# A change to a kernel

A Trainium2 kernel in raw Bass. Each change is traced through the code before it is run; then its result is given, and at the end why.

## The inputs

From the reference program:

~~~python
kernel_name = 'mk_decoder_postln_d1_seqx_r4_98a34b'
~~~

The reference program's inputs, by name, type and shape:

~~~text
x: float32 [4, 512, 256]
ctx_1024: float32 [4, 512, 256]
L0_attn_w_in: float32 [128, 256]
L0_attn_w_out: float32 [256, 128]
L0_attn_w_gate: float32 [256, 256]
L0_attn_b_gate: float32 [256]
L0_attn_log_decay: float32 [64]
L0_attn_frequency: float32 [64]
L0_attn_coupling: float32 [4, 16, 16]
L0_attn_w_mlp1: float32 [1024, 256]
L0_attn_b_mlp1: float32 [1024]
L0_attn_w_mlp2: float32 [256, 1024]
L0_attn_b_mlp2: float32 [256]
L0_attn_ln1_g: float32 [256]
L0_attn_ln1_b: float32 [256]
L0_attn_ln2_g: float32 [256]
L0_attn_ln2_b: float32 [256]
L0_xattn_wq_w: float32 [256, 256]
L0_xattn_wq_b: float32 [256]
L0_xattn_wk_w: float32 [256, 256]
L0_xattn_wk_b: float32 [256]
L0_xattn_wv_w: float32 [256, 256]
L0_xattn_wv_b: float32 [256]
L0_xattn_wo_w: float32 [256, 256]
L0_xattn_wo_b: float32 [256]
L0_ffn_Wr: float32 [48, 256]
L0_ffn_W1: float32 [48, 4, 256, 256]
L0_ffn_b1: float32 [48, 4, 256]
L0_ffn_W2: float32 [48, 4, 256, 64]
L0_ffn_b2: float32 [48, 4, 64]
~~~

## The kernel

This version passes the check below. Parts that the changes do not touch are left out, as marked.

~~~python
from contextlib import ExitStack
import numpy as np
import concourse.bass as bass
from concourse import mybir
F32 = mybir.dt.float32
BF16 = mybir.dt.bfloat16
U32 = mybir.dt.uint32
I32 = mybir.dt.int32
ALU = mybir.AluOpType
ACT = mybir.ActivationFunctionType
AX = mybir.AxisListType
P = 128
B, T, D = 4, 512, 256
TT = T // P
KT = D // P
# ... lines 16 to 23 left out
NG = NH // GH
# ... lines 25 to 84 left out
    def now(self, b, k):
        return (b * self.per + (self.per + k)) * self.unit
    def before(self, b, k):
        return (b * self.per + k) * self.unit
def build(nc, x, ctx_in, w_in, w_gate, w_out, coupling, w_mlp1, w_mlp2, w_q, w_kv, w_o, w_r,
# ... lines 90 to 94 left out
    with stack:
# ... lines 96 to 99 left out
        def signal(name, per, unit=1):
            return Signal(sem(name), per, unit)
# ... lines 102 to 115 left out
        wkv_s = sb("wkv_s", [P, KT, 2 * D])
# ... lines 117 to 130 left out
        def carve(n):
            a = used[0]
            used[0] += n
            assert used[0] <= ARENA, used
            return A[:, a:a + n]
        wm1_s = carve(KT * MLP).rearrange("p (k n) -> p k n", k=KT)
        wm2_s = carve(MT * D).rearrange("p (k n) -> p k n", k=MT)
        xT2 = carve(KT * T).rearrange("p (k n) -> p k n", k=KT)
        xn = carve(TT * D).rearrange("p (t n) -> p t n", t=TT)
        wi_s = carve(KT * 256).rearrange("p (k n) -> p k n", k=KT)
        wg_s = carve(KT * D).rearrange("p (k n) -> p k n", k=KT)
        wc_s = carve(2 * D).rearrange("p (k n) -> p k n", k=2)
        wout_s = carve(2 * D).rearrange("p (k n) -> p k n", k=2)
        hid = carve(MT * T).rearrange("p (k n) -> p k n", k=MT)
        mlp_end = used[0]
        cb_s = carve(P)
        decay = carve(T)
        rot = carve(T)
        rot2 = carve(T)
        ysc = carve(T)
        yc = carve(T)
        ys = carve(T)
        xT1 = carve(KT * T).rearrange("p (k n) -> p k n", k=KT)
        gz = carve(TT * D).rearrange("p (t n) -> p t n", t=TT)
        hg = carve(TT * D).rearrange("p (t n) -> p t n", t=TT)
        ph_i = carve(C).bitcast(I32)
        ph = carve(C)
        ph_n = carve(C)
        ph_m = carve(C)
        mag = carve(1)
        xn1 = carve(TT * D).rearrange("p (t n) -> p t n", t=TT)
        used[0] = 0
        KTs = carve(NH * T // 2).bitcast(BF16).rearrange("p (h n) -> p h n", h=NH)
        QTs = carve(NH * T // 2).bitcast(BF16).rearrange("p (h n) -> p h n", h=NH)
        pbs = carve(2 * GH * T)
        pb = [pbs[:, n * GH * T:(n + 1) * GH * T].rearrange("p (h n) -> p h n", h=GH)
              for n in range(2)]
        oTs = carve(T)
        assert used[0] >= mlp_end
# ... lines 170 to 178 stand in the diff
        qr = over[:, NPC * KT * T // 2:NPC * KT * T // 2 + KT * T]\
            .rearrange("p (k n) -> p k n", k=KT)
        x2b = over[:, W1C:W1C + TT * D].rearrange("p (t n) -> p t n", t=TT)
        yr = Y[:, :, :].rearrange("p a d -> p (a d)")
        otok = yr[:, 1024:2048].rearrange("p (t n) -> p t n", t=TT)
        oT2 = yr[:, 2048:3072].rearrange("p (k n) -> p k n", k=KT)
        xs = yr[:, 3072:4096].rearrange("p (t n) -> p t n", t=TT)
        x2T = aT
        LGs = sb("LGs", [64, B, T])
        assert NPC * KT * T // 2 + KT * T <= W1C
        used[0] = 0
        slot = [ring_a[:, n, :] for n in range(3)] + [A[:, prepared:prepared + W1C + W2C]]
        slot += [carve(W1C + W2C) for _ in range(3)]
        assert used[0] <= prepared <= ARENA - W1C - W2C
        w1_of = [w[:, 0:W1C].rearrange("p (e k n) -> p e k n", e=2, k=KT) for w in slot]
        w2_of = [w[:, W1C:].rearrange("p (e s m k) -> p e s m k", e=2, s=S, m=M2 // P)
                 for w in slot]
        apart_sums = [slot[n][:, 0:B * TT * D].rearrange("p (a d) -> p a d", d=D)
                      for n in (RING - 1, 0)]
        x_flat = X[:, :, :].rearrange("p a d -> p (a d)")
        LG2 = yr[:, 0:1024]
        top_v = yr[:, 1024:1088]
        top_i = yr[:, 1088:1152].bitcast(U32)
        top_f = yr[:, 1152:1216]
        pick = yr[:, 1216:1280]
        sel_v = yr[:, 1280:1344]
        sel_i = yr[:, 1344:1408]
        far_v = yr[:, 1408:1472]
        far_i = yr[:, 1472:1536]
        tw = yr[0:32, 1536:1664]
        ti = yr[0:32, 1664:1792]
        smx = yr[:, 1792:1800]
        wcol = yr[:, 1800:1824]
        icol = yr[:, 1824:1848].bitcast(U32)
        jcol = yr[:, 1848:1872].bitcast(U32)
        icf = yr[:, 1872:1896]
        jcf = yr[:, 1896:1920]
# ... lines 216 to 222 left out
        flat = [m[:, :, :].rearrange("p k n -> p (k n)") for m in (wkv_s, wq_s, wo_s)] + [row]
# ... lines 224 to 227 left out
        xg = [reuse() for _ in range(RING)]
        xgT = x_flat[:, 3584:3840].rearrange("p (k n) -> p k n", k=KT)
        ye = [reuse() for _ in range(RING)]
        small = reuse()
        gidx = [small[:, n:n + 1].bitcast(U32) for n in range(RING)]
        sidx = [small[:, RING + n:RING + n + 1].bitcast(U32) for n in range(RING)]
        fstats = small[:, 128:128 + B * TT * 6].rearrange("p (a n) -> p a n", n=6)
        fmv = small[:, 32:32 + B * TT * 2].rearrange("p (a n) -> p a n", n=2)
        fve = small[:, 64:64 + B * TT]
        frstd = small[:, 80:80 + B * TT]
        fshift = small[:, 96:96 + B * TT]
        w_vec = sem("w_vec")
        w_in_s = sem("w_in_s")
        w_mix = sem("w_mix")
        w_gate_s = sem("w_gate_s")
        rows_in = sem("rows_in")
        w_mlp = sem("w_mlp")
        w_att = sem("w_att")
        consts = sem("consts")
        setup = sem("setup")
        trig = sem("trig")
        wc_mm = sem("wc_mm")
        x_in = signal("x_in", 1, 16)
        ln1 = signal("ln1", 2 * TT + TT)
        rs1 = signal("rs1", 2)
        xt1 = signal("xt1", 1)
        xe1 = signal("xe1", 2)
        beta = signal("beta", 2)
        rots = signal("rots", 5)
        gpre = signal("gpre", 1)
        gact = signal("gact", 1)
        yrot = signal("yrot", 2)
        hmm = signal("hmm", 1)
        hgs = signal("hgs", 1)
        res = signal("res", 3)
        ln2 = signal("ln2", 3 * TT)
        rs2 = signal("rs2", 2)
        xt2 = signal("xt2", 1)
        xe2 = signal("xe2", 2)
        m1 = signal("m1", MT)
        silu = signal("silu", MT)
        m2 = signal("m2", 1)
        ln3 = signal("ln3", 1 + 3 * TT)
        rs3 = signal("rs3", 2)
        c_in = signal("c_in", 1, 16)
        xs_in = signal("xs_in", 1, 16)
        xob = signal("xob", 1)
        xtp = signal("xtp", KT)
        xte = signal("xte", KT)
        kpr = signal("kpr", KT)
        qpr = signal("qpr", KT)
        ksa = signal("ksa", KT + 1)
        ksd = signal("ksd", KT + 1)
        qsa = signal("qsa", KT + 1)
        qsd = signal("qsd", KT + 1)
        k_out = signal("k_out", 1, 16)
        q_out = signal("q_out", 1, 16)
        kq_in = [signal(f"kq_in{g}", NRD, 16) for g in range(NG)]
        ones = sem("ones")
        vpr = signal("vpr", 2)
        vev = signal("vev", 2)
        smm = signal("smm", NG * NSH)
        mxs = signal("mxs", NG * NSH)
        mneg = signal("mneg", NG * 4)
        ntp = signal("ntp", NG * 2)
        nte = signal("nte", NG * 2)
        stm = signal("stm", NG * NSH)
        exq = signal("exq", NG * NSH)
        msk = signal("msk", NG * TT)
        pvs = signal("pvs", NG * TT)
        oev = signal("oev", NG)
        otp = signal("otp", NG)
        odv = signal("odv", NG * 2)
        o2t = signal("o2t", KT)
        o2e = signal("o2e", KT)
        omm = signal("omm", 2)
        ln4 = signal("ln4", 2 + 3 * TT)
        rs4 = signal("rs4", 2)
        x2t = signal("x2t", KT)
        x2e = signal("x2e", KT)
        lgm = signal("lgm", 1)
        lge = signal("lge", 1)
        x2o = signal("x2o", 2, 16)
        zsum = sem("zsum")
        b1_in = sem("b1_in")
# ... lines 313 to 355 left out
        ctx_v = ctx_in.rearrange("b (k p) t -> b p k t", p=P)
# ... lines 357 to 375 left out
                                        if not (first and ahead < 0 or last and ahead > 0))
                    do(b, g, j, prev, then, *steps)
        early = [(name, 0, k) for name in ("query_in", "key") for k in range(KT)]
        middle = [("split_k", 0, 0), ("query", 0, 0), ("query", 0, 1), ("split_q", 0, 0)]
        late = [(name, 0, k) for *_, name, k, ahead in IN_TIME if name == "value" and ahead > 0]
        finish = [(name, B - 1, k) for *_, name, k, ahead in IN_TIME if ahead < 0]
        block = stack.enter_context(nc.Block())
        @block.sync
        def _(sp):
            sp.sem_inc(x_in.s, 16)
            sp.dma_start(X[:, 0:TT, :], x_v[0]).then_inc(x_in.s, 16)
            sp.dma_start(wi_s, w_in.rearrange("(k p) n -> p k n", p=P)).then_inc(w_in_s, 16)
            sp.dma_start(wg_s, w_gate.rearrange("(k p) n -> p k n", p=P)).then_inc(w_gate_s, 16)
            sp.dma_start(wm1_s, w_mlp1.rearrange("(k p) n -> p k n", p=P)).then_inc(w_mlp, 16)
            sp.dma_start(wm2_s, w_mlp2.rearrange("(k p) n -> p k n", p=P)).then_inc(w_mlp, 16)
            with sp.Fori(1, B) as b:
                sp.wait_ge(x_in.s, x_in.before(b, 1))
                sp.dma_start(X[:, bass.ts(b, TT), :], x_v[b]).then_inc(x_in.s, 16)
            sp.dma_start(row[:, R_M2:RCOLS], rows[:, R_M2:].to_broadcast([P, RCOLS - R_M2]))\
                .then_inc(rows_in, 16)
            sp.dma_start(wkv_s[:], w_kv.rearrange("(k p) n -> p k n", p=P)).then_inc(w_att, 16)
            sp.dma_start(wq_s[:], w_q.rearrange("(k p) n -> p k n", p=P)).then_inc(w_att, 16)
            sp.dma_start(wo_s[:], w_o.rearrange("(k p) n -> p k n", p=P)).then_inc(w_att, 16)
            sp.dma_start(wr_s[:], w_r.rearrange("(k p) n -> p k n", p=P)).then_inc(w_att, 16)
            sp.wait_ge(x_in.s, x_in.now(B - 1, 1))
            sp.wait_ge(rows_in, 16)
            sp.wait_ge(w_mlp, 32)
            sp.wait_ge(w_att, 64)
            def weights(u, p, first=True, second=True):
                if first:
                    sp.dma_start(slot[u][:, 0:W1C], experts[p][:, 0:W1C])\
                        .then_inc(w1_ring[u].s, 16)
                if second:
                    sp.dma_start(slot[u][:, W1C:], experts[p][:, W1C:])\
                        .then_inc(w2_ring[u].s, 16)
            for u in (1, 2):
                weights(u, u)
            sp.wait_ge(consts, CONSTS)
            for a in range(1, 4):
                sp.dma_start(sums_all[a], wide(zrow[:], B * TT)).then_inc(zsum, 16)
            sp.sem_inc(c_in.s, 16)
            sp.sem_inc(xs_in.s, 16)
            sp.sem_inc(x2o.s, 32)
            sp.sem_inc(k_out.s, 16)
            sp.sem_inc(q_out.s, 16)
# ... lines 421 to 428 stand in the diff
            def split_out(b, query_first=True):
                for g in kq_in:
                    sp.wait_ge(g.s, g.before(b, NRD))
                for query in (query_first, not query_first):
                    if query:
                        sp.wait_ge(qsd.s, qsd.now(b, KT + 1))
                        sp.dma_start(pieces_v[1], qp).then_inc(q_out.s, 16)
                    else:
                        sp.wait_ge(ksd.s, ksd.now(b, KT + 1))
                        sp.dma_start(pieces_v[0], kp).then_inc(k_out.s, 16)
            def group_in(b, g):
                sp.wait_ge(stm.s, stm.before(b, (g + 1) * NSH))
                heads = slice(GH * g, GH * g + GH)
                at = GH * (g % 2)
                for n, (dst, runs) in enumerate(((KTs, K_RUNS), (QTs, Q_RUNS))):
                    first = 0
                    if g == 0:
                        landed = (k_out, q_out)[n]
                        sp.wait_ge(landed.s, landed.now(b, 1))
                    for c, step, count in runs:
                        part = pieces[n, c:c + (count if step else 1), g // 2]\
                            .rearrange("c (d h) t -> c d h t", d=HD)[:, :, at:at + GH, :]\
                            .rearrange("c d h t -> c d (h t)")
                        if not step:
                            part = part.to_broadcast([count, HD, GH * T])
                        sp.dma_start(dst[first:first + HD * count, heads, :]
                                     .rearrange("p h t -> p (h t)"), part).then_inc(kq_in[g].s, 16)
                        first += HD * count
            def outputs(b):
                sp.wait_ge(ln4.s, ln4.now(b, 2 + 3 * TT))
                sp.dma_start(x2_v[b], x2b).then_inc(x2o.s, 16)
                sp.dma_start(sums_v[0, b], x2b).then_inc(x2o.s, 16)
            sp.wait_ge(ln2.s, ln2.now(B - 1, 3 * TT))
# ... lines 462 to 467 stand in the diff
            for g in (0, 1):
                group_in(0, g)
            sp.wait_ge(m2.s, m2.now(B - 1, 1))
# ... lines 471 to 480 stand in the diff
                    outputs(b - 1)
                for g in (2, 3):
                    group_in(b + 1, g)
            weights(0, 0, second=False)
            sp.wait_ge(vpr.s, vpr.now(B - 1, 2))
            weights(3, 3)
            outputs(B - 2)
            outputs(B - 1)
            for g in w1_ring + w2_ring + b_ring:
                sp.sem_inc(g.s, 16)
            sp.wait_ge(lge.s, lge.now(B - 1, 1))
            sp.dma_start(b1_s, b1).then_inc(b1_in, 16)
            sp.wait_ge(x2o.s, x2o.now(B - 1, 2))
            sp.wait_ge(x2t.s, x2t.now(B - 1, KT))
            for u in range(RING):
                if u not in (1, 2, 3):
                    weights(u, u, first=(u > 0))
                sp.dma_start(b2_s[u], b2[u]).then_inc(b_ring[u].s, 16)
            weights(RING, NP - 1)
            def refill(r, ring):
                for u in ring:
                    sp.wait_ge(h1m.s, h1m.now((r - 1) * RING + u, 2))
                    weights(u, r * RING + u, second=False)
                    sp.wait_ge(y2m.s, y2m.now((r - 1) * RING + u, 1))
                    weights(u, r * RING + u, first=False)
                    sp.dma_start(b2_s[u], b2[r * RING + u]).then_inc(b_ring[u].s, 16)
            with sp.Fori(1, NP // RING - 1) as r:
                refill(r, range(RING))
            refill(NP // RING - 1, range(RING - 1))
            sp.wait_ge(y2m.s, y2m.now(NP - RING - 1, 1))
            sp.dma_start(b2_s[RING - 1], b2[NP - 1]).then_inc(b_ring[RING - 1].s, 16)
            sp.wait_ge(scattered[1], 16 * APART // 2)
            for b in range(B):
                tiles = slice(b * TT, (b + 1) * TT)
                sp.wait_ge(y2m.s, y2m.now(NP - RING + b, 1))
                sp.dma_start(apart_sums[0][:, tiles, :], sums_v[2, b]).then_inc(apart_in[b], 16)
                sp.wait_ge(h1m.s, h1m.now(NP - RING + b + 2, 2))
# ... lines 518 to 531 left out
        def _(pool):
            for g in (rs1, yrot, res, rs2, rs3):
                pool.sem_inc(g.s, g.per)
# ... lines 535 to 556 left out
            def root(norm, rs, b, k):
                pool.wait_ge(norm.s, norm.now(b, k))
                pool.sem_inc(pool_held, 1)
# ... lines 560 to 570 left out
            def ahead(b):
                xb, yb = X[:, bass.ts(b, TT), :], Y[:, bass.ts(b, TT), :]
                pool.wait_ge(ln2.s, ln2.now(b, 3 * TT))
                pool.sem_inc(pool_held, 1)
# ... lines 575 to 577 left out
                pool.sem_inc(pool_held, 1)
# ... lines 579 to 587 left out
            recurrence(0)
            with pool.Fori(0, B - 2) as b:
                recurrence(b + 1)
                root(ln3, rs3, b, 1 + 2 * TT)
            recurrence(B - 1, then=False)
            root(ln3, rs3, B - 2, 1 + 2 * TT)
            pool.wait_ge(hmm.s, hmm.now(B - 1, 1))
            pool.memset(Vb, 0.0).then_inc(vset, 1)
            pool.wait_ge(vset, 1)
            pool.memset(Vb[:, :, :, HD:HD + 1], 1.0).then_inc(vset, 1)
            pool.wait_ge(vset, 2)
            pool.wait_ge(m1.s, m1.now(B - 1, MT))
            for g in range(NG):
                if g == 2:
                    pool.wait_ge(m2.s, m2.now(B - 1, 1))
                pool.memset(KTs[SK:SX, GH * g:GH * g + GH, :], 1.0).then_inc(ones, 1)
            pool.wait_ge(ones, NG)
            root(ln3, rs3, B - 1, 1 + 2 * TT)
            pool.wait_ge(rs3.s, rs3.now(B - 1, 2))
            for g in (xob, msk, rs4):
                pool.sem_inc(g.s, g.per)
            def with_bias(b):
                xb = X[:, bass.ts(b, TT), :]
                pool.wait_ge(xs_in.s, xs_in.now(b, 1))
                pool.sem_inc(pool_held, 1)
                pool.tensor_tensor(xb, xb, wide(row[:, R_O:R_O + D], TT), ALU.add)\
                    .then_inc(xob.s, 1)
            def pool_slot(b, g, j, prev, then, *steps):
                pool.wait_ge(exq.s, exq.now(b, g * NSH + FIRST[j] + len(SHARED[j])))
                pool.sem_inc(pool_held, 1)
                pool.affine_select(out=pb[j % 2][:, :, 0:P], in_=pb[j % 2][:, :, 0:P],
                                   compare_op=ALU.is_ge, fill=0.0, base=0,
                                   pattern=[[0, GH], [1, P]], channel_multiplier=-1)\
                    .then_inc(msk.s, 1)
                for name, c, k in steps[0] + steps[1] + steps[2] + steps[3]:
                    if name == "bias":
                        with_bias(c)
# ... lines 625 to 631 stand in the diff
            for g in (gix, six):
                pool.sem_inc(g.s, g.per * g.unit)
            pool.wait_ge(lge.s, lge.now(B - 1, 1))
            pool.wait_ge(xtp.s, xtp.now(B - 1, KT))
            pool.memset(off[0:64, :], 0.0).then_inc(offs, 1)
            pool.memset(off[64:P, :], float(B * T)).then_inc(offs, 1)
            pool.memset(pair_of, 0.0).then_inc(offs, 1)
            pool.wait_ge(offs, 3)
            pool.affine_select(out=pair_of, in_=pair_of, compare_op=ALU.not_equal, fill=1.0, base=0,
                               pattern=[[-1, 2], [0, CAP]], channel_multiplier=1).then_inc(offs, 1)
            pool.wait_ge(topk, TOPK)
            pool.wait_ge(zsum, 48)
            pool.wait_ge(x2o.s, x2o.now(B - 1, 2))
            def gather(p, u, again=False):
                if again:
                    pool.wait_ge(xgt.s, xgt.now(p - RING, 1))
                    pool.sem_inc(pool_held, 1)
                pool.tensor_copy(gidx[u], icol[:, bass.ds(p, 1)]).then_inc(gix.s, 1)
                pool.wait_ge(gix.s, gix.now(p, 1))
                pool.sem_inc(pool_held, 1)
                pool.indirect_dma_start(
                    xg[u], None, x2_rows,
                    bass.IndirectOffsetOnAxis(ap=gidx[u], axis=0)).then_inc(gathered[u], 16)
            def rows_of(p, u):
                pool.tensor_copy(sidx[u % RING], jcol[:, bass.ds(p, 1)]).then_inc(six.s, 1)
            def scatter(p, u):
                pool.wait_ge(six.s, six.now(p, 1))
                pool.sem_inc(pool_held, 1)
                home, ahead = chain(p)
                if ahead > 0:
                    pool.wait_ge(scattered[home], 16 * ahead)
                pool.wait_ge(yws.s, p + 3)
                pool.sem_inc(pool_held, 1)
                pool.indirect_dma_start(
                    sums, bass.IndirectOffsetOnAxis(ap=sidx[u], axis=0), ye[u], None,
                    compute_op=ALU.add).then_inc(scattered[home], 16)
            for p in range(RING):
# ... lines 669 to 698 left out
        def _(dve):
            for g in (ln1, rots, gpre, hgs, ln2, ln3):
                dve.sem_inc(g.s, g.per)
# ... lines 702 to 706 left out
            def statistics(sig, src, first, b, k):
                tile = lambda t: src[:, first + t, :]
                dve.sem_inc(dve_held, 1)
# ... lines 710 to 712 left out
                dve.sem_inc(dve_held, 1)
# ... lines 714 to 808 left out
            with dve.Fori(0, B - 2) as b:
# ... lines 810 to 815 left out
            for g in (vev, ksd, qsd, mxs, mneg, odv, ln4):
                dve.sem_inc(g.s, g.per)
# ... lines 818 to 834 left out
            def dve_value(b, m):
                dve.wait_ge(vpr.s, vpr.now(b, m + 1))
# ... lines 837 to 889 left out
                                  X[:, bass.ds(b * TT + 2 * m, 2), :], ALU.add).then_inc(ln4.s, 1)
            def dve_stats(b, k):
                dve.wait_ge(ln4.s, ln4.now(b, 2))
                statistics(ln4, x2b, 0, b, 2)
            def dve_norm(b, k):
                norm(ln4, rs4, x2b, lambda t: x2b[:, t, :], 0, b)
            dve_steps = {"key": rest(ksa, ksd, kp, kr, V_K), "query": rest(qsa, qsd, qp, qr, V_Q),
                         "value": dve_value, "split_k": last_piece(ksa, ksd, kp, kr),
                         "split_q": last_piece(qsa, qsd, qp, qr), "output": dve_output,
                         "stats": dve_stats, "norm": dve_norm}
            def dve_do(steps):
                for name, c, k in steps:
                    if name in dve_steps:
                        dve_steps[name](c, k)
            def dve_slot(b, g, j, prev, then, *steps):
                shares = SCORED[j] if then is not None else ([], [], [])
                of = len(SHARED[j])
                half = len(shares[0]) * min(MID, of) // of
                maxima(then, shares[0][:half])
                dve_do(steps[0])
                maxima(then, shares[0][half:])
                if j == 0 and prev is not None:
                    divide(*prev)
                dve_do(steps[1])
                maxima(then, shares[1])
                dve_do(steps[2])
                maxima(then, shares[2])
                if j == 2 and then is not None:
                    negate(*then)
                dve_do(steps[3])
            spare_banks[:] = 2, 3
            dve_do(early + middle + late)
            ln_out(B - 1)
            spare_banks[:] = 5, 7
            for share in SCORED:
                for banks in share:
                    maxima((0, 0), banks)
# ... lines 927 to 933 stand in the diff
            dve_do(finish)
            for g in (hed, hbs, yws):
                dve.sem_inc(g.s, g.per)
            steps = [0]
            def then(ins):
                steps[0] += 1
                ins.then_inc(topk, 1)
                dve.wait_ge(topk, steps[0])
            dve.wait_ge(lge.s, lge.now(B - 1, 1))
            for a in range(2):
                then(dve.tensor_copy(LG2[64 * a:64 * a + 64, :].rearrange("p (b n) -> p b n", b=2),
                                     LGs[:, 2 * a:2 * a + 2, :]))
            for r in range(CAP // 8):
                v = top_v[:, 8 * r:8 * r + 8]
                then(dve.max(v, LG2))
                then(dve.max_index(top_i[:, 8 * r:8 * r + 8], v, LG2))
                if r + 1 < CAP // 8:
                    then(dve.match_replace(LG2, v, LG2, NEG))
            then(dve.tensor_copy(top_f, top_i))
            then(dve.tensor_scalar(top_f[64:P, :], top_f[64:P, :], float(B * T // 2), None,
                                   ALU.add))
            lo = slice(0, 64)
            then(dve.tensor_copy(far_v[lo, :], top_v[64:P, ::-1]))
            then(dve.tensor_copy(far_i[lo, :], top_f[64:P, ::-1]))
            then(dve.tensor_tensor(pick[lo, :], top_v[lo, :], far_v[lo, :], ALU.is_ge))
            then(dve.tensor_tensor(sel_v[lo, :], top_v[lo, :], far_v[lo, :], ALU.max))
            then(dve.tensor_tensor(sel_i[lo, :], top_f[lo, :], far_i[lo, :], ALU.subtract))
            then(dve.tensor_tensor(sel_i[lo, :], sel_i[lo, :], pick[lo, :], ALU.mult))
            then(dve.tensor_tensor(sel_i[lo, :], sel_i[lo, :], far_i[lo, :], ALU.add))
            then(dve.tensor_reduce(smx[lo, 0:1], sel_v[lo, :], AX.X, ALU.max))
            then(dve.tensor_scalar(smx[lo, 1:2], smx[lo, 0:1], -1.0, None, ALU.mult))
            shifted = steps[0]
            assert shifted == SHIFTED, shifted
            col_of = far_i[lo, :]
            then(dve.tensor_scalar(col_of, sel_i[lo, :], float(1 / P), 0.5 / P - 0.5, ALU.mult,
                                   ALU.add))
            then(dve.tensor_scalar(col_of, col_of, ROUND, None, ALU.add))
# ... lines 971 to 1024 left out
            with dve.Fori(1, NP // RING - 1) as r:
# ... lines 1026 to 1070 left out
        def _(act):
            for g in (xe1, gact, xe2, silu):
                act.sem_inc(g.s, g.per)
# ... lines 1074 to 1108 left out
            with act.Fori(0, B - 2) as b:
# ... lines 1110 to 1118 left out
            for g in (xte, ksa, qsa, nte, exq, oev, o2e, x2e, lge):
                act.sem_inc(g.s, g.per)
# ... lines 1121 to 1141 left out
            def minus_max(b, g):
                for m in range(2):
                    act.wait_ge(ntp.s, ntp.now(b, 2 * g + m + 1))
                    act.activation(QTs[SK:SX, GH * g + 2 * m:GH * g + 2 * m + 2, :],
                                   spare(m).bitcast(BF16)[SK:SX, :]
                                   .rearrange("p (h n) -> p h n", h=2), ACT.Copy)\
                        .then_inc(nte.s, 1)
# ... lines 1149 to 1157 left out
                        pb[j % 2][:, heads[0]:heads[-1] + 1, 0:w],
                        bank(exp_banks[(g * NSH + n) % 2])[:, 0:len(heads) * w]
                        .rearrange("p (h n) -> p h n", h=len(heads)),
                        ACT.Exp, scale=float(HD) ** -0.5).then_inc(exq.s, 1)
                    yield n - FIRST[j] + 1
            def group_out(b, g):
                act.wait_ge(otp.s, otp.now(b, g) if g > 0 else otp.before(b, NG))
                act.wait_ge(pvs.s, pvs.now(b, TT * (g + 1)))
                act.activation(oTs, bank(6), ACT.Copy).then_inc(oev.s, 1)
            act_steps = {"query_in": plain(xtp, xte, aT),
                         "key": first_piece(kpr, ksa, k_out, kp, V_K),
                         "query": first_piece(qpr, qsa, q_out, qp, V_Q),
                         "split_k": middle_piece(ksd, ksa, kp, kr),
                         "split_q": middle_piece(qsd, qsa, qp, qr),
                         "heads": plain(o2t, o2e, oT2), "turn": plain(x2t, x2e, x2T),
                         "logits": act_logits}
            def act_do(steps):
                for name, c, k in steps:
                    if name in act_steps:
                        act_steps[name](c, k)
            def act_slot(b, g, j, prev, then, *steps):
                if j == 0 and prev is not None:
                    group_out(*prev)
                for n in exponentials(b, g, j):
                    if n == min(MID, len(SHARED[j])):
                        act_do(steps[0])
                act_do(steps[1] + steps[2])
                if j == TT - 1 and then is not None:
                    minus_max(*then)
                act_do(steps[3])
            spare_banks[:] = 2, 3
            hidden(B - 1, range(4))
            act_do(early)
            hidden(B - 1, range(4, 6))
            act_do(middle)
            hidden(B - 1, range(6, MT))
            act_do(late)
# ... lines 1195 to 1201 stand in the diff
            act_do(finish)
            for g in (xge, hea, gel):
                act.sem_inc(g.s, g.per)
            act.wait_ge(topk, SHIFTED)
            act.activation(sel_v[0:64, :], sel_v[0:64, :], ACT.Exp, bias=smx[0:64, 1:2],
                           accum_out=smx[0:64, 2:3]).then_inc(wexp, 1)
            def tokens(p):
                act.wait_ge(xgt.s, xgt.now(p, 1))
                act.wait_ge(h1m.s, h1m.before(p, 2))
                act.activation(xgT.rearrange("p k n -> p (k n)"), bank(0)[:, 0:KT * P], ACT.Copy)\
                    .then_inc(xge.s, 1)
            def first_half(p):
                act.wait_ge(h1m.s, h1m.now(p, 1))
                act.wait_ge(htm.s, htm.before(p, 1))
                act.activation(HB[:, 0:512], bank(1), ACT.Copy).then_inc(hea.s, 1)
            def gelu(p):
                for a in range(2):
                    act.wait_ge(hbs.s, hbs.now(p, a + 1))
                    act.activation(hb[:, a * 512:(a + 1) * 512], hb[:, a * 512:(a + 1) * 512],
                                   ACT.Gelu).then_inc(gel.s, 1)
            tokens(0)
            first_half(0)
            tokens(1)
            gelu(0)
            with act.Fori(0, NP // RING - 1) as r:
                for u in range(RING):
                    p = r * RING + u
                    first_half(p + 1)
                    tokens(p + 2)
                    gelu(p + 1)
            for u in range(RING):
                p = NP - RING + u
                if p + 1 < NP:
                    first_half(p + 1)
                if p + 2 < NP:
                    tokens(p + 2)
                if p + 1 < NP:
# ... lines 1239 to 1253 left out
        def _(pe):
            for g in (xt1, beta, hmm, xt2, m1, m2):
                pe.sem_inc(g.s, g.per)
# ... lines 1257 to 1325 left out
            with pe.Fori(0, B - 2) as b:
                expand(b, range(MT))
                mix(b + 1)
                pe.wait_ge(gpre.s, gpre.now(b + 1, 1))
                shrink(b, range(TT))
                turn_1(b + 2)
                turn_2(b + 1)
                project(b + 2, ln3.now(b, 1))
            expand(B - 2, range(MT))
            mix(B - 1)
            pe.wait_ge(gpre.s, gpre.now(B - 1, 1))
            shrink(B - 2, range(TT))
            turn_2(B - 1)
            for g in (xtp, kpr, qpr, vpr, smm, ntp, stm, pvs, otp, o2t, omm, x2t, lgm):
                pe.sem_inc(g.s, g.per)
            pe.wait_ge(w_att, 16 * 4)
            read_by = {0: None, 1: None}
            def take(k, sig, value):
                if read_by[k % 2] is not None:
                    pe.wait_ge(*read_by[k % 2])
                read_by[k % 2] = (sig.s, value)
                return spare(k)
            def turned(o, src, k):
                for t in range(TT):
                    mm = pe.transpose(o[:, t * P:(t + 1) * P], src[:, t, k * P:(k + 1) * P],
                                      ident[:])
                return mm
            def pe_query_in(b, k):
                if k == 0:
                    pe.wait_ge(xs_in.s, xs_in.now(b, 1))
                turned(take(k, xte, xte.now(b, k + 1)), xs, k).then_inc(xtp.s, 1)
            def projected(o, xt, w, m):
                for t in range(2):
                    for k in range(KT):
                        mm = pe.matmul(o[:, t * D:(t + 1) * D],
                                       xt[:, k, (2 * m + t) * P:(2 * m + t + 1) * P], w[:, k, :],
                                       start=(k == 0), stop=(k == KT - 1))
                return mm
            def pe_features(o, w, xt):
                for k in range(KT):
                    mm = pe.matmul(o, w[:, k, :], xt[:, k, :], start=(k == 0), stop=(k == KT - 1))
# ... lines 1367 to 1373 stand in the diff
                pe_features(take(m, qsd, qsd.now(b, m + 1)), wq_s[:, :, m * P:(m + 1) * P], aT)\
                    .then_inc(qpr.s, 1)
            def pe_value(b, m):
                pe.wait_ge(c_in.s, c_in.now(b, 1))
# ... lines 1378 to 1384 stand in the diff
            def scores(group, banks):
                for i, u, heads in banks:
                    b, g = group
                    w = (i + 1) * P
                    if u == 0:
                        pe.wait_ge(kq_in[g].s, kq_in[g].now(b, NRD))
                    if u >= 3 or g > 0:
                        pe.wait_ge(mxs.s, mxs.now(b, NSH * g + u - 2))
                    else:
                        pe.wait_ge(mxs.s, mxs.before(b, LAST_IN_BANK[u]))
                    o = bank(score_banks[(g * NSH + u) % 3])
                    pe.matmul(o[:, 0:len(heads) * w].rearrange("p (h n) -> p h n", h=len(heads))
                              [:, :, i * P:w], identb[:], wide(causal[:], len(heads)),
                              start=True, stop=False, skip_group_check=True)
                    for a, h in enumerate(heads):
                        mm = pe.matmul(o[:, a * w:(a + 1) * w],
                                       QTs[0:SK, g * GH + h, i * P:(i + 1) * P],
                                       KTs[0:SK, g * GH + h, 0:w], start=False, stop=True,
                                       skip_group_check=True)
                    mm.then_inc(smm.s, 1)
            def minus_max(b, g):
                pe.wait_ge(mneg.s, mneg.now(b, 4 * (g + 1)))
                for m in range(2):
                    o = take(m, nte, nte.now(b, 2 * g + m + 1)).bitcast(BF16)
                    for h in range(2):
                        for i in range(TT):
                            mm = pe.transpose(o[SK:SX, (TT * h + i) * P:(TT * h + i + 1) * P],
                                              nst[:, g % 2, i, 2 * m + h, :], identb[:])
                    mm.then_inc(ntp.s, 1)
            def shifted(b, g, j):
                w = T - j * P
                for n, heads in enumerate(SHARED[j], FIRST[j]):
                    if j == 0 and heads[0] % 2 == 0:
                        pe.wait_ge(nte.s, nte.now(b, 2 * g + heads[0] // 2 + 1))
                    if n >= 2 or g > 0:
                        pe.wait_ge(exq.s, exq.now(b, g * NSH + n - 1))
                    else:
# ... lines 1422 to 1439 left out
            def heads_out(b, g):
                pe.wait_ge(oev.s, oev.now(b, g + 1))
                o = take(1, odv, odv.now(b, 2 * g + 2))
# ... lines 1443 to 1445 left out
            def pe_heads(b, k):
                pe.wait_ge(odv.s, odv.now(b, NG * (k + 1)))
                turned(take(k, o2e, o2e.now(b, k + 1)), otok, k).then_inc(o2t.s, 1)
            def pe_output(b, m):
                pe.wait_ge(o2e.s, o2e.now(b, KT))
                projected(take(m, ln4, ln4.now(b, m + 1)), oT2, wo_s, m).then_inc(omm.s, 1)
            def pe_turn(b, k):
                pe.wait_ge(ln4.s, ln4.now(b, 2 + 3 * TT))
                turned(take(k, x2e, x2e.now(b, k + 1)), x2b, k).then_inc(x2t.s, 1)
            def pe_logits(b, k):
                pe.wait_ge(x2e.s, x2e.now(b, KT))
                o = take(0, lge, lge.now(b, 1))
# ... lines 1458 to 1468 left out
            def pe_slot(b, g, j, prev, then, *steps):
                shares = SCORED[j] if then is not None else ([], [], [])
                of = len(SHARED[j])
                for n, _ in enumerate(shifted(b, g, j)):
                    scores(then, shares[0][n * len(shares[0]) // of:
                                           (n + 1) * len(shares[0]) // of])
                    if n + 1 == min(MID, of):
                        pe_do(steps[0])
                if j == 0 and prev is not None:
                    heads_out(*prev)
                pe_do(steps[1])
                scores(then, shares[1])
                pe_do(steps[2])
                if j == TT - 1 and then is not None:
                    minus_max(*then)
                if j > 0:
                    values(b, g, j - 1)
                scores(then, shares[2])
                if j == TT - 1:
                    values(b, g, j)
                pe_do(steps[3])
            spare_banks[:] = 2, 3
            expand(B - 1, range(4))
            read_by.update({k: (hgs.s, hgs.now(B - 1, 1)) for k in range(2)})
            pe_do(early)
            expand(B - 1, range(4, 6))
            pe_do(middle)
            expand(B - 1, range(6, MT))
            pe_do(late)
            pe.wait_ge(ln3.s, ln3.now(B - 2, 1))
            shrink(B - 1, range(TT))
            for k in range(2):
                pe.wait_ge(*read_by[k])
            pe.wait_ge(silu.s, silu.now(B - 1, MT))
            pe.wait_ge(ln3.s, ln3.now(B - 1, 1))
            read_by.update({0: None, 1: None})
            spare_banks[:] = 5, 7
            for share in SCORED:
                for banks in share:
                    scores((0, 0), banks)
# ... lines 1509 to 1520 stand in the diff
            for g in (xgt, h1m, htm, y2m):
                pe.sem_inc(g.s, g.per)
            pe.wait_ge(topk, CHOSEN)
            pe.transpose(bank(0)[:, 0:32], tw, ident[0:32, 0:32])
            pe.transpose(bank(0)[:, 32:64], ti, ident[0:32, 0:32]).then_inc(icm, 1)
            pe.wait_ge(topk, TOPK)
            pe.wait_ge(lge.s, lge.now(B - 1, 1))
            def tokens(p, u, r):
                pe.wait_ge(gathered[u], 16 * (r + 1))
                pe.wait_ge(xge.s, xge.before(p, 1))
                for k in range(KT):
                    mm = pe.transpose(bank(0)[:, k * P:(k + 1) * P],
                                      xg[u][:, k * P:(k + 1) * P], ident[:])
                mm.then_inc(xgt.s, 1)
            def first(p, u, r):
                pe.wait_ge(xge.s, xge.now(p, 1))
                pe.wait_ge(w1_ring[u].s, w1_ring[u].now(r, 1))
                for n in range(2):
                    pe.wait_ge((hea, hed)[n].s, (hea, hed)[n].before(p, 1))
                    for k in range(KT):
                        for e in range(2):
                            mm = pe.matmul(bank(1 + n)[CAP * e:CAP * (e + 1), :],
                                           xgT[:, k, CAP * e:CAP * (e + 1)],
                                           w1_of[u][:, e, k, n * 512:(n + 1) * 512],
                                           start=(k == 0), stop=(k == KT - 1))
                    mm.then_inc(h1m.s, 1)
            def across(p):
                for a in range(2):
                    pe.wait_ge((hea, hed)[a].s, (hea, hed)[a].now(p, 1))
                    pe.wait_ge(hbs.s, hbs.before(p, a + 1))
                    for c in range(4):
                        n = 4 * a + c
                        mm = pe.transpose(bank(3 + a)[:, c * P:(c + 1) * P],
                                          HB[:, n * P:(n + 1) * P], ident[:])
                    mm.then_inc(htm.s, 1)
            def second(p, u, r, weights=None):
# ... lines 1557 to 1584 left out
            with pe.Fori(0, NP // RING - 1) as r:
# ... lines 1586 to 1660 left out
~~~

## The check

Each version is built for the chip and then run in the instruction-level simulator with its race detector on. The run must end, and the outputs must be finite and agree with the reference within bounds. A version can fail by a data race, a semaphore race, a deadlock, NaN or inf, wrong values, a read of memory that it has not written, or a refusal by the build. The simulator fills memory that was never written with NaN and refuses most reads of bytes that still belong to an earlier tile.

## Change 1, to the kernel above

~~~diff
--- before.py
+++ after.py
@@ -170,9 +170,9 @@
         aT = carve(KT * T).rearrange("p (k n) -> p k n", k=KT)
         Vb = carve(TT * NH * VW).rearrange("p (t h v) -> p t h v", t=TT, h=NH)
         prepared = used[0]
-        cT = carve(KT * T).rearrange("p (k n) -> p k n", k=KT)
         kp = carve(NPC * KT * T // 2).bitcast(BF16).rearrange("p (c k n) -> p c k n", c=NPC, k=KT)
         kr = carve(KT * T).rearrange("p (k n) -> p k n", k=KT)
+        cTs = [carve(KT * T).rearrange("p (k n) -> p k n", k=KT) for _ in range(2)]
         over = ring_a[:, 0, :]
         qp = over[:, 0:NPC * KT * T // 2].bitcast(BF16)\
             .rearrange("p (c k n) -> p c k n", c=NPC, k=KT)
@@ -421,8 +421,9 @@
             for g in kq_in:
                 sp.sem_inc(g.s, NRD * 16)
             def context_in(b):
-                sp.wait_ge(vpr.s, vpr.before(b, 2))
-                sp.dma_start(cT, ctx_v[b]).then_inc(c_in.s, 16)
+                if b >= 2:
+                    sp.wait_ge(vpr.s, vpr.now(b - 2, 2))
+                sp.dma_start(cTs[b % 2], ctx_v[b]).then_inc(c_in.s, 16)
             def tokens_in(b):
                 sp.wait_ge(xtp.s, xtp.before(b, KT))
                 sp.dma_start(xs, X[:, bass.ts(b, TT), :]).then_inc(xs_in.s, 16)
@@ -462,6 +463,7 @@
             sp.wait_ge(res.s, res.now(B - 1, 3))
             tokens_in(0)
             context_in(0)
+            context_in(1)
             split_out(0, query_first=False)
             tokens_in(1)
             sp.wait_ge(m1.s, m1.now(B - 1, MT))
@@ -471,10 +473,10 @@
             for g in (2, 3):
                 group_in(0, g)
             for b in range(B - 1):
-                context_in(b + 1)
                 split_out(b + 1)
                 if b + 2 < B:
                     tokens_in(b + 2)
+                    context_in(b + 2)
                 for g in (0, 1):
                     group_in(b + 1, g)
                 if b > 0:
@@ -625,7 +627,7 @@
                     elif name == "stats":
                         root(ln4, rs4, c, 2 + 2 * TT)
             slots(0, pool_slot, first=True)
-            with pool.Fori(1, B - 1) as b:
+            for b in range(1, B - 1):
                 slots(b, pool_slot)
             slots(B - 1, pool_slot, last=True)
             root(ln4, rs4, B - 1, 2 + 2 * TT)
@@ -927,7 +929,7 @@
             negate(0, 0)
             ln_out_norm(B - 1)
             slots(0, dve_slot, first=True)
-            with dve.Fori(1, B - 1) as b:
+            for b in range(1, B - 1):
                 slots(b, dve_slot)
             slots(B - 1, dve_slot, last=True)
             divide(B - 1, NG - 1)
@@ -1195,7 +1197,7 @@
             spare_banks[:] = 5, 7
             minus_max(0, 0)
             slots(0, act_slot, first=True)
-            with act.Fori(1, B - 1) as b:
+            for b in range(1, B - 1):
                 slots(b, act_slot)
             slots(B - 1, act_slot, last=True)
             group_out(B - 1, NG - 1)
@@ -1367,7 +1369,7 @@
                 return mm
             def pe_key(b, m):
                 pe.wait_ge(c_in.s, c_in.now(b, 1))
-                pe_features(take(m, ksd, ksd.now(b, m + 1)), wkv_s[:, :, m * P:(m + 1) * P], cT)\
+                pe_features(take(m, ksd, ksd.now(b, m + 1)), wkv_s[:, :, m * P:(m + 1) * P], cTs[b % 2])\
                     .then_inc(kpr.s, 1)
             def pe_query(b, m):
                 pe.wait_ge(xte.s, xte.now(b, KT))
@@ -1378,7 +1380,7 @@
                 o = take(m, vev, vev.now(b, m + 1))
                 for t in range(TT):
                     for k in range(KT):
-                        mm = pe.matmul(o[:, t * P:(t + 1) * P], cT[:, k, t * P:(t + 1) * P],
+                        mm = pe.matmul(o[:, t * P:(t + 1) * P], cTs[b % 2][:, k, t * P:(t + 1) * P],
                                        wkv_s[:, k, D + m * P:D + (m + 1) * P],
                                        start=(k == 0), stop=(k == KT - 1))
                 mm.then_inc(vpr.s, 1)
@@ -1509,12 +1511,8 @@
             minus_max(0, 0)
             pe.wait_ge(ones, NG)
             slots(0, pe_slot, first=True)
-            for k in range(2):
-                pe.wait_ge(*read_by[k])
-            with pe.Fori(1, B - 1) as b:
-                read_by.update({m: (nte.s, nte.now(b, m + 1)) for m in range(2)})
+            for b in range(1, B - 1):
                 slots(b, pe_slot)
-            read_by.update({m: (nte.s, nte.now(B - 1, m + 1)) for m in range(2)})
             slots(B - 1, pe_slot, last=True)
             heads_out(B - 1, NG - 1)
             pe_do(finish)
~~~

### Trace

1. The hunks in order.
   - Arena carve: the single `cT` is dropped from `prepared`. `kp` and `kr` move down by KT*T = 1024 columns, and `cTs` adds two buffers of 1024 columns after them.
   - `context_in`: waits on `vpr.now(b - 2, 2)` only for b >= 2, and writes `cTs[b % 2]`. It signals `c_in`.
   - Sync prologue: `context_in(1)` is added right after `context_in(0)`.
   - Sync loop: `context_in(b + 1)` is removed before `split_out(b + 1)`. `context_in(b + 2)` is added after `tokens_in(b + 2)`.
   - Pool, DVE, ACT and PE: the `Fori(1, B - 1)` becomes a Python `range`.
   - `pe_key`, `pe_value`: read `cTs[b % 2]`.
   - PE: the drain of `read_by` and the two `read_by.update` calls around the loop are removed.

2. Carve: does the larger block fit? The old total after `prepared` was 1024 + NPC*512 + 1024, and the new one is 1024 columns more. `assert NPC * KT * T // 2 + KT * T <= W1C` bounds the `kp` plus `kr` part by W1C, so the whole is at most W1C + 2048. `assert used[0] <= prepared <= ARENA - W1C - W2C` reserves W1C + W2C past `prepared`. W2C stands in omitted lines, but its view has e=2, m=M2//P and a trailing k. The first layer's 1024 hidden columns for two experts suggest 4096 for W1C and, against 64 outputs each, about 1024 for W2C; the new total is 4608. The fit is therefore expected, not proven.

3. Aliasing at the start: do the moved buffers cover live data of the first phase? The old and new places lie past `oTs`, `aT` and `Vb`, and can only meet late first-phase buffers such as `xT1`, `gz`, `hg` and `xn1`. Before the loads, SP runs `sp.wait_ge(ln2.s, ln2.now(B - 1, 3 * TT))` and `sp.wait_ge(res.s, res.now(B - 1, 3))`, which stand after the last mixing stage. `kp` is written only after `kpr`, which follows `c_in`. Some reader lines are omitted, but the printed waits cover that stage.

4. Aliasing at the end: `weights(3, 3)` writes `slot[3]` from `prepared`, over `kp`, `kr` and both `cTs`. It follows `sp.wait_ge(vpr.s, vpr.now(B - 1, 2))`, so all value matmuls have read `cTs`; keys of the same batch feed earlier. The store from `kp` in `split_out(B - 1)` is awaited by `group_in(B - 1, 0)` through `k_out.now`. This closes.

5. Buffer reuse: could context 2 overwrite context 0 while it is being read? `context_in(2)` writes `cTs[0]` after `vpr.now(0, 2)`, both value steps of batch 0. TensorE matmuls complete in program order, and `split_out(1)` before it waits for `ksd.now(1, KT + 1)`, so the keys of batch 0 are past too. Context 3 waits `vpr.now(1, 2)` for `cTs[1]`. This closes.

6. Deadlock: in trip b=0 SP runs `split_out(1)`, `tokens_in(2)`, `context_in(2)`, then `group_in(1, 0)`. `context_in(2)` needs the values of batch 0. The old order waited `vpr.before(1, 2)`, the same values, before even `split_out(1)`, so the new wait is no earlier demand on PE. Trip b=1 waits `vpr.now(1, 2)`, which the old order also asked before `split_out(2)`. Trip b=2 loads nothing, since 4 < 4 is false. All four contexts are loaded. No cycle appears.

7. Unrolled loops: b becomes the integers 1 and 2. `Signal.now` and `before` are plain arithmetic, and `bass.ts(b, TT)` is already used with integers, as in `tokens_in(0)`. For PE, `take` sets `read_by[k % 2] = (sig.s, value)` at each use, so the entry left by batch b-1 is the true last reader for batch b. The removed updates were needed to state that for a register loop. Without them the first `take` of batch 1 waits for the real previous reader. This closes.

8. Semaphore count of `c_in`: `c_in = signal("c_in", 1, 16)`, with `now(b, k) = (b * per + per + k) * unit`. So `now(0, 1)` = 32, `now(1, 1)` = 48, `now(2, 1)` = 64 and `now(3, 1)` = 80. SP pre-increments with `sp.sem_inc(c_in.s, 16)`, then each load adds 16. The totals match.

9. Who orders the loads of one `c_in`? In the old code `context_in(1)` stood behind `vpr.before(1, 2)` = `vpr.now(0, 2)`. The values of batch 0 read `cT` only after `c_in.now(0, 1)`, so load 0 had landed before load 1 was issued. In the new code `context_in(0)` and `context_in(1)` are adjacent on SP, and for b < 2 no wait stands between them. Both add to `c_in` while in flight.

10. Does the shared queue rescue it? The Trainium skill, on DMA, says a DMA's 16 counts come from engines that finish independently, that completion is not FIFO per issuing engine, and that with two DMAs in flight on one semaphore the wait for the first can pass on early counts of the second. Here PE's `pe.wait_ge(c_in.s, c_in.now(b, 1))` with b=0 wants 32 from 16. Eight counts of load 0 and eight of load 1 satisfy it, with part of `cTs[0]` still unwritten. The early `key` steps then read `cTs[0]`. Nothing else in `pe_key` shows that load 0 has landed.

11. Other pairs: is context 2 also in flight with context 1? `split_out(1)` waits `ksd.now(1, KT + 1)`, which needs the keys of batch 1, which need `c_in` >= 48. With loads 0 and 1 the only ones issued, 48 means both landed. `split_out(2)` likewise proves load 2 landed before load 3. Only the first pair is open.

12. How do other streams share a semaphore? `w_mlp` takes two loads, but its printed SP wait asks for the total 32. `kq_in` waits ask for all NRD, and `x2o` for both stores. `x_in` waits `x_in.before(b, 1)` before each load after the first, and `tokens_in(1)` waits `xtp.before(1, KT)`, which implies that `xs` landed. So the intermediate wait on `c_in` at 32 with two loads open is new.

13. Weighing: the space and aliasing steps close as far as printed, apart from the W2C width. The unrolled loops and PE's reader records close. The fault of steps 9 and 10 is present on every schedule: a wait at 32 that increments of either load can meet. It sits at the first key projection of batch 0. The unordered read of `cTs[0]` is its consequence, so the forecast is a semaphore race on `c_in`, reported ahead of any data race.

Verdict before the run: it fails with a semaphore race (chance of passing: 5 in 100).

### Result

The version failed with a semaphore race.

~~~text
SemaphoreRace: PE (I-4686) waits for semaphore $133 c_in >= 32, which can be met by SP (I-113) (incremented it to 32) and also by SP (I-114) (incremented it to 48): on hardware the wait may pass after either.
~~~

## Trying a fix

Steps 9 and 10 found this: PE (I-4686) waits for `c_in` >= 32; SP's I-113 and I-114 are likely `context_in(0)` and `context_in(1)`. The repair must order load 1 after load 0's full count; one SP wait between the two calls keeps both buffers and the early load.

~~~diff
--- before.py
+++ after.py
@@ -464,4 +464,5 @@
             tokens_in(0)
             context_in(0)
+            sp.wait_ge(c_in.s, c_in.now(0, 1))
             context_in(1)
             split_out(0, query_first=False)
~~~

With only load 0 open, 32 means that all of it landed. Load 1 is issued after that, so its increments come after those that PE's wait counted. Later loads follow `split_out`, whose `ksd` wait proves the preceding load. The new wait needs only a load already issued, so it adds no deadlock. The remaining risk is a fault that the race hid, in the moved arena buffers or the unrolled loops, whose code is partly omitted. Chance of passing: 84 in 100.

The patched version passed the check.

The pass confirms that one SP wait between the two calls removes the race; the patched version was not run on a chip. It cures the fault: load 1 is issued only after load 0 has fully landed. It gives up the overlap of these two loads and keeps both buffers, the early load and the unrolled loops. Calling `context_in(1)` after `split_out(0, query_first=False)` would likely serve too, through its `ksd` wait; that was not run. The text before the run says that the repair must order load 1 after load 0's full count, which is too strict: a semaphore for each buffer, each with its own count, would also keep the increments of load 1 out of PE's wait for load 0.

## Why change 1 failed

A wait for at least a count made up by DMA increments is safe against a DMA increment that it did not count only when that increment is ordered after the wait, or after the increments that it counted. The message names an increment of I-114 that is ordered after neither. The Trainium skill's DMA page gives the effect on a chip: two loads in flight can fill a count early, so a chip could read stale parts of `cTs[0]`. Before the change, the wait on `vpr.before(b, 2)` kept one context load open at a time.

The trace in hindsight. Steps 9 and 10 decided it, and both hold. Step 11 holds too: `split_out` already orders contexts 2 and 3, so one wait in the prologue was enough.

Step 2 rested on left-out lines and a guess for W2C. The patched version keeps the same `cTs` carve, so its pass settles the space doubt for the build. Step 3 partly rested on omitted reader lines. The doubts of steps 3, 5, 6 and 7 on aliasing, reuse, deadlock and unrolled loops are settled for the simulator by the patched version, which keeps the `vpr` waits, the order of the loads, the unrolled loops and PE's `read_by` records.

To carry over. When a change double-buffers a DMA load, check whether two loads can now be in flight on one semaphore while a consumer waits for the first one's count. If so, give each buffer its own semaphore with its own count, or let the issuing engine wait for the first load's full count before it issues the second, or issue the second only after something that the consumer signals behind its wait.
